# A change to a kernel

A Trainium2 kernel in Tile for eight cores. Each change is traced through the code before it is run; then its result is given, and at the end why.

## The inputs

From the reference program:

~~~python
kernel_name = 'mk_flamingo_gated_d1_seqx_r4_c3582e'
~~~

The reference program's inputs, by name, type and shape, before any split over the cores:

~~~text
x: bfloat16 [16, 256, 512]
ctx_1024: bfloat16 [16, 256, 256]
fside_BxSx2_0: bfloat16 [16, 256, 2]
g_xattn: bfloat16 [1]
g_ffn: bfloat16 [1]
L0_xattn_Wq: bfloat16 [512, 512]
L0_xattn_Wkv: bfloat16 [256, 1024]
L0_xattn_Wout: bfloat16 [512, 512]
L0_xattn_bout: bfloat16 [512]
L0_ffn_gate_w: bfloat16 [512, 8]
L0_ffn_up_w: bfloat16 [512, 2048]
L0_ffn_down_w: bfloat16 [2048, 512]
L0_ffn_expert_weight: bfloat16 [512, 512]
L0_ffn_ln_gamma: bfloat16 [512]
L0_ffn_ln_beta: bfloat16 [512]
~~~

## The kernel

This version passes the check below. Lines that stand in the diff are not repeated here, as marked.

~~~python
import numpy as np
import ml_dtypes
import concourse.bass as bass
from concourse import mybir
# ... lines 5 to 16 stand in the diff
        "x": (m, None, None),
        "ctx_1024": (m, None, None),
# ... lines 19 to 60 stand in the diff
    with ExitStack() as st:
        P1 = st.enter_context(tc.tile_pool(name="one", bufs=1))
        PW = st.enter_context(tc.tile_pool(name="work", bufs=2))
        PP = st.enter_context(tc.tile_pool(name="probs", bufs=4))
        PS_L = st.enter_context(tc.tile_pool(name="psl", bufs=2, space=bass.MemoryType.PSUM))
        PS_M = st.enter_context(tc.tile_pool(name="psm", bufs=3, space=bass.MemoryType.PSUM))
        PS_1 = st.enter_context(tc.tile_pool(name="ps1", bufs=1, space=bass.MemoryType.PSUM))
# ... lines 68 to 76 stand in the diff
        wg = P1.tile([128, 4, 8], BF, name="wg")
        wu = [P1.tile([128, 4, 1024], BF, name=f"wu{i}") for i in range(2)]
        wd = [P1.tile([128, 8, 512], BF, name=f"wd{i}") for i in range(2)]
        gx = P1.tile([128, 1], BF, name="gx")
        gf = P1.tile([128, 1], BF, name="gf")
        bo = P1.tile([128, 512], BF, name="bo")
        gam = P1.tile([128, 512], BF, name="gam")
        bet = P1.tile([128, 512], BF, name="bet")
        def bc(ap):
            return ap.unsqueeze(0).to_broadcast([128] + list(ap.shape))
        def rows(ap):
# ... lines 88 to 136 stand in the diff
        xnT2 = P1.tile([128, NB, 4, NTOK], BF, name="xnT2")
        ysend = P1.tile([128, NB, 2, 512], BF, name="ysend")
        hT = P1.tile([128, 16, NTOK], BF, name="hT")
        recv = [[P1.tile([128, 8, 512], BF, name=f"recv{b}{t}") for t in range(2)] for b in range(NB)]
        tgx = P1.tile([128, 1], F32, name="tgx")
        tgf = P1.tile([128, 1], F32, name="tgf")
# ... lines 143 to 289 stand in the diff
            lg = [PS_L.tile([128, 2, 2, NTOK], F32, name="lg", tag="lg") for _ in range(2)]
# ... lines 291 to 298 stand in the diff
                nc.scalar.activation(pr[:], lg[jp][:], ACT.Exp, scale=0.25)
                prs.append(pr)
            return prs
        def weigh(b, t, e, prs):
            if e == 0:
                U_ps[b, t] = PS_1.tile([128, 2, 8, 17], F32, name="U", tag="U")
            U = U_ps[b, t]
            for j in range(4):
                hh = 2 * j + e
                for qt in range(2):
                    for kt in range(2):
                        nc.tensor.matmul(U[:, qt, hh, :], prs[j // 2][:, j % 2, kt, qt * 128:(qt + 1) * 128],
                                         Va[:, b, kt, 8 * t + hh, :], start=(kt == 0), stop=(kt == 1),
                                         skip_group_check=True)
            if e == 1:
                R = Rall[:, b, t]
                nc.vector.reciprocal(R, U[:, :, :, 16])
                an = PW.tile([128, 2, 8, 16], BF, name="an")
                nc.vector.tensor_tensor(an[:], U[:, :, :, 0:16], R.unsqueeze(3).to_broadcast([128, 2, 8, 16]), OP.mult)
                an_[b, t] = an
        def attn_T(b, t):
            tp_ = mmtile([128, NTOK], BF, "tpa")
# ... lines 321 to 342 stand in the diff
            for k in range(4):
                nc.tensor.matmul(pg[:], xnT2[:, b, k, tk], wg[:, k, :], start=(k == 0), stop=(k == 3))
            m8 = PW.tile([128, 8], F32, name="m8")
            nc.vector.max(m8[:], pg[:])
            s2 = PW.tile([128, 1], F32, name="s2")
            nc.vector.tensor_tensor(s2[:], m8[:, 0:1], m8[:, 1:2], OP.add)
# ... lines 349 to 358 stand in the diff
                for k in range(4):
# ... lines 360 to 372 stand in the diff
            pd = pd_[b, t]
# ... lines 374 to 472 stand in the diff
~~~

## The check

Each version is built for the chip and then run in the instruction-level simulator with its race detector on. The run must end, and the outputs must be finite and agree with the reference within bounds. A version can fail by a data race, a semaphore race, a deadlock, NaN or inf, wrong values, a read of memory that it has not written, or a refusal by the build. The simulator fills memory that was never written with NaN and refuses most reads of bytes that still belong to an earlier tile. Tile gives a tile its slot at its first write; tiles of one tag take their slots in the order in which the code first writes them, while other ready work may be reordered; a deadlock over slots is found when the kernel is built. The race detector takes semaphore waits and drains, with what follows from them, as order. Queue order serves between TensorE's matmuls and transposes, except in the row-tile case below; on another engine it does not order a compute instruction's write after an earlier compute instruction's read, whatever the distance. It also counts as data races, when nothing orders them, two engines on one PSUM bank and 32-partition quadrant, reads included; two matmuls from different row tiles of one tiling mode into one bank and quadrant; and two Pool instructions in which different Q7 cores both read or both write the same 16 partitions, the cores being counted from each operand's start partition. A wait on an engine's compute instruction covers its earlier compute instructions. Most reads of SBUF or PSUM bytes last written under another tensor's name are refused, padding included.

## Change 1, to the kernel above

~~~diff
--- before.py
+++ after.py
@@ -5,12 +5,16 @@
 from contextlib import ExitStack
 BF = mybir.dt.bfloat16
 F32 = mybir.dt.float32
+I32 = mybir.dt.int32
 ACT = mybir.ActivationFunctionType
 OP = mybir.AluOpType
 ENG = mybir.EngineType
+AX = mybir.AxisListType
 NB = 2
 NTOK = 256
 EPS = 1e-5
+MAGIC = 12582912.0
+LO, HI = 2.0 ** -64, 2.0 ** 64
 def input_shard_spec():
     m = ("core_a", "core_b", "hbm")
     return {
@@ -19,42 +23,23 @@
         "fside_BxSx2_0": (m, None, None),
     }
 def _consts():
-    cols = {}
-    parts = []
-    n = 0
-    def put(name, a):
-        nonlocal n
-        a = np.asarray(a, np.float32)
-        full = np.zeros((128, a.shape[1]), np.float32)
-        full[: a.shape[0]] = a
-        cols[name] = (n, n + a.shape[1])
-        parts.append(full)
-        n += a.shape[1]
+    freq = 10000.0 ** (-np.arange(4) / 4.0) / (2 * np.pi)
+    r = np.arange(16)
+    turns = freq[(r % 8) // 2]
     d = np.arange(128)
-    put("ident", np.eye(128))
-    freq = 10000.0 ** (-np.arange(4) / 4.0)
-    f = np.zeros((2, 128))
-    for i in range(128):
-        r = i % 16
-        f[r // 8, i] = freq[(r % 8) // 2] / (2 * np.pi) * (-1.0 if r % 2 == 0 else 1.0)
-    rows = []
-    rest = f.copy()
-    for _ in range(3):
-        h = rest.astype(ml_dtypes.bfloat16).astype(np.float64)
-        rows.append(h)
-        rest = rest - h
-    fs = np.concatenate(rows + [np.zeros((2, 128))], 0)
-    fc = fs.copy()
-    fc[6, :] = 0.25
-    put("fsin", fs)
-    put("fcos", fc)
     even = ((d // 16) % 2 == 0).astype(np.float32)
-    put("mask", np.stack([even, 1 - even], 1))
-    return np.concatenate(parts, 1).astype(ml_dtypes.bfloat16), cols
+    w = np.zeros((128, 35), np.float32)
+    w[:, 0:16] = turns * np.where(r % 2 == 0, -1.0, 1.0)
+    w[:, 16:32] = turns
+    w[:, 32] = even
+    w[:, 33] = 1 - even
+    w[:, 34] = 1.0
+    ident = np.eye(128).astype(ml_dtypes.bfloat16)
+    return np.concatenate([ident, w.view(ml_dtypes.bfloat16)], 1)
 def kernel(tc, ins, outs):
     nc = tc.nc
     out = outs[0]
-    cdata, cc_ = _consts()
+    cdata = _consts()
     cdram = nc.inline_tensor(cdata, name="consts_d")
     NCOL = cdata.shape[1]
     groups = [list(range(8))]
@@ -68,9 +53,9 @@
         cst = P1.tile([128, NCOL], BF, name="cst")
         x = [P1.tile([128, 2, 512], BF, name=f"x{b}") for b in range(NB)]
         cx = [P1.tile([128, 2, 256], BF, name=f"cx{b}") for b in range(NB)]
-        pos = P1.tile([128, NB, 2, 2], BF, name="pos")
-        wq = P1.tile([128, 4, 512], BF, name="wq")
-        wk = P1.tile([128, 2, 512], BF, name="wk")
+        pos = P1.tile([128, NB * 2, 2], BF, name="pos")
+        wq = [P1.tile([128, 4, 256], BF, name=f"wq{i}") for i in range(2)]
+        wk = [P1.tile([128, 2, 256], BF, name=f"wk{i}") for i in range(2)]
         wv = P1.tile([128, 2, 512], BF, name="wv")
         wo = P1.tile([128, 4, 512], BF, name="wo")
         we = P1.tile([128, 4, 512], BF, name="we")
@@ -88,49 +73,41 @@
             return ap.rearrange("(k p) n -> p k n", p=128)
         ld = nc.sync.dma_start
         kvv = rows(ins["L0_xattn_Wkv"])
+        qv = rows(ins["L0_xattn_Wq"])
+        ld(out=x[0][:], in_=rows(ins["x"][0]))
+        nc.scalar.dma_start(out=pos[:], in_=ins["fside_BxSx2_0"].rearrange("b (t p) d -> p (b t) d", p=128))
+        nc.scalar.dma_start(out=cst[:], in_=cdram[:, :])
         ld(out=cx[0][:], in_=rows(ins["ctx_1024"][0]))
-        ld(out=x[0][:], in_=rows(ins["x"][0]))
-        nc.scalar.dma_start(out=pos[:], in_=ins["fside_BxSx2_0"].rearrange("b (t p) d -> p b t d", p=128))
-        nc.scalar.dma_start(out=cst[:], in_=cdram[:, :])
-        ld(out=wk[:], in_=kvv[:, :, 0:512])
-        ld(out=wq[:], in_=rows(ins["L0_xattn_Wq"]))
+        ld(out=wk[0][:], in_=kvv[:, :, 0:256])
+        ld(out=wq[0][:], in_=qv[:, :, 0:256])
         ld(out=wv[:], in_=kvv[:, :, 512:1024])
+        ld(out=wk[1][:], in_=kvv[:, :, 256:512])
+        ld(out=wq[1][:], in_=qv[:, :, 256:512])
+        ld(out=x[1][:], in_=rows(ins["x"][1]))
         ld(out=cx[1][:], in_=rows(ins["ctx_1024"][1]))
-        ld(out=x[1][:], in_=rows(ins["x"][1]))
         ld(out=gx[:], in_=bc(ins["g_xattn"][:]))
+        ld(out=gf[:], in_=bc(ins["g_ffn"][:]))
         ld(out=bo[:], in_=bc(ins["L0_xattn_bout"][:]))
         ld(out=wo[:], in_=rows(ins["L0_xattn_Wout"]))
-        ld(out=wg[:], in_=rows(ins["L0_ffn_gate_w"]))
-        ld(out=we[:], in_=rows(ins["L0_ffn_expert_weight"]))
         upv = rows(ins["L0_ffn_up_w"])
         dnv = rows(ins["L0_ffn_down_w"])
         for i in range(2):
             ld(out=wu[i][:], in_=upv[:, :, i * 1024:(i + 1) * 1024])
-        ld(out=gf[:], in_=bc(ins["g_ffn"][:]))
+        ld(out=wg[:], in_=rows(ins["L0_ffn_gate_w"]))
+        ld(out=we[:], in_=rows(ins["L0_ffn_expert_weight"]))
         ld(out=gam[:], in_=bc(ins["L0_ffn_ln_gamma"][:]))
         ld(out=bet[:], in_=bc(ins["L0_ffn_ln_beta"][:]))
         for i in range(2):
             ld(out=wd[i][:], in_=dnv[:, 8 * i:8 * i + 8])
-        def C(name):
-            a, b = cc_[name]
-            return cst[:, a:b]
-        ident = C("ident")
-        maskf = P1.tile([128, 2], F32, name="maskf")
-        mhalf = P1.tile([128, 8], F32, name="mhalf")
-        nc.gpsimd.memset(mhalf[:], -0.5)
-        pos8 = P1.tile([128, NB, 2, 8], BF, name="pos8")
-        nc.gpsimd.memset(pos8[:], 1.0)
+        ident = cst[:, 0:128]
+        cf = cst[:, 128:NCOL].bitcast(F32)
+        maskf = cf[:, 32:34]
+        onesf = cf[:, 34:35]
         Va = P1.tile([128, NB, 2, 32, 17], BF, name="Va")
-        nc.gpsimd.memset(Va[:, :, :, :, 16:17], 1.0)
-        wqs = P1.tile([128, 4, 512], BF, name="wqs")
-        wks = P1.tile([128, 2, 512], BF, name="wks")
-        sint = P1.tile([128, NB, NTOK], BF, name="sint")
-        cost = P1.tile([128, NB, NTOK], BF, name="cost")
-        posT = P1.tile([8, NB * NTOK], BF, name="posT")
-        MAGIC = 12582912.0
+        tabs = P1.tile([128, NB, 2, NTOK], BF, name="tabs")
         xnT = P1.tile([128, NB, 4, NTOK], BF, name="xnT")
         cT = P1.tile([128, NB, 2, NTOK], BF, name="cT")
-        QT = P1.tile([128, NB, 4, NTOK], BF, name="QT")
+        KQ = P1.tile([128, NB, 4, 2, NTOK], BF, name="KQ")
         KM = P1.tile([128, NB, 4, 2, NTOK], BF, name="KM")
         aT = P1.tile([128, NB, 4, NTOK], BF, name="aT")
         x2 = P1.tile([128, NB, 2, 512], F32, name="x2")
@@ -143,147 +120,95 @@
         gamt = P1.tile([128, 512], BF, name="gamt")
         bett = P1.tile([128, 512], F32, name="bett")
         bot = P1.tile([128, 512], F32, name="bot")
+        Rall = P1.tile([128, NB, 4, 2, 8], F32, name="Rall")
+        mhalf = P1.tile([128, 8], F32, name="mhalf")
+        junk = P1.tile([128, 8], F32, name="junk")
         vcopy = nc.vector.tensor_copy
+        SHUF = [i ^ 1 for i in range(32)]
         def acopy(o, i):
             nc.scalar.activation(o, i, ACT.Copy)
         def mmtile(shape, dt, name):
             return PS_M.tile(shape, dt, name=name, tag="mm")
-        def swap(dst, src):
-            for c in range(2):
-                nc.gpsimd.tensor_copy(dst.rearrange("p k (i c) -> p k i c", c=2)[:, :, :, c],
-                                      src.rearrange("p k (i c) -> p k i c", c=2)[:, :, :, 1 - c])
-        def tables():
-            for i in range(3):
-                vcopy(pos8[:, :, :, 2 * i:2 * i + 2], pos[:])
-            pp = mmtile([8, NB, 2, 128], BF, "pp")
-            for b in range(NB):
-                for t in range(2):
-                    nc.tensor.transpose(pp[:, b, t, :], pos8[:, b, t, :], ident)
-            vcopy(posT[:], pp[:].rearrange("p b t c -> p (b t c)"))
-            for fn, tab in (("fcos", cost), ("fsin", sint)):
-                tp = mmtile([128, NB * NTOK], F32, "tp")
-                nc.tensor.matmul(tp[:], C(fn)[0:8, :], posT[:], start=True, stop=True)
-                rn = PW.tile([128, NB * NTOK], F32, name="rn", tag="fw")
-                nc.vector.tensor_scalar(rn[:], tp[:], MAGIC, MAGIC, OP.add, OP.subtract)
-                rr = PW.tile([128, NB * NTOK], F32, name="rr", tag="fy")
-                nc.vector.tensor_tensor(rr[:], tp[:], rn[:], OP.subtract)
-                nc.scalar.activation(tab[:].rearrange("p b n -> p (b n)"), rr[:], ACT.Sin, scale=6.2831845)
-        def layernorm_stats(src, nt, tag):
-            st_ = PW.tile([128, nt, 6], F32, name="st", tag=tag + "st")
-            mv = PW.tile([128, nt, 2], F32, name="mv", tag=tag + "mv")
-            for t in range(nt):
-                nc.vector.bn_stats(st_[:, t, :], src(t))
-                nc.vector.bn_aggr(mv[:, t, :], st_[:, t, :])
-            ve = PW.tile([128, nt], F32, name="ve", tag=tag + "ve")
-            rs = PW.tile([128, nt], F32, name="rs", tag=tag + "rs")
-            nc.gpsimd.tensor_scalar(ve[:], mv[:, :, 1], EPS, None, OP.add)
-            nc.gpsimd.tensor_tensor(rs[:], ve[:], mhalf[:, 0:nt], OP.pow)
+        def stats(src):
+            s_ = PW.tile([128, 6], F32, name="st", tag="st", bufs=4)
+            mv = PW.tile([128, 2], F32, name="mv", tag="mv", bufs=6)
+            nc.vector.bn_stats(s_[:], src)
+            nc.vector.bn_aggr(mv[:], s_[:])
+            ve = PW.tile([128, 1], F32, name="ve", tag="ve", bufs=4)
+            rs = PW.tile([128, 1], F32, name="rs", tag="rs", bufs=6)
+            nc.gpsimd.tensor_scalar(ve[:], mv[:, 1:2], EPS, None, OP.add)
+            nc.gpsimd.tensor_tensor(rs[:], ve[:], mhalf[:, 0:1], OP.pow)
             return mv, rs
+        fr = {}
+        def x_stats(b, t):
+            fr[b, t] = stats(x[b][:, t, :])
+        def x_norm(b, t):
+            mv, rs = fr[b, t]
+            xn = PW.tile([128, 512], BF, name="xn", bufs=3)
+            nc.vector.tensor_scalar(xn[:], x[b][:, t, :], mv[:, 0:1], rs[:, 0:1], OP.subtract, OP.mult)
+            fr[b, t] = xn
         def transposes(dst, src, n, cp):
             tp_ = mmtile([128, n, 128], BF, "tp_")
             for k in range(n):
                 nc.tensor.transpose(tp_[:, k, :], src[:, k * 128:(k + 1) * 128], ident)
             cp(dst, tp_[:])
+        def x_front(b, t):
+            transposes(xnT[:, b, :, t * 128:(t + 1) * 128], fr[b, t], 4, vcopy)
         def ctx_front(b):
             tp_ = mmtile([128, 2, NTOK], BF, "tpc")
             for t in range(2):
                 for k in range(2):
                     nc.tensor.transpose(tp_[:, k, t * 128:(t + 1) * 128], cx[b][:, t, k * 128:(k + 1) * 128], ident)
             acopy(cT[:, b], tp_[:])
-        fr = {}
-        def x_stats(b):
-            mv, rs = layernorm_stats(lambda t: x[b][:, t, :], 2, "l1")
-            fr[b] = []
-            for t in range(2):
-                xn = PW.tile([128, 512], BF, name="xn")
-                nc.vector.tensor_scalar(xn[:], x[b][:, t, :], mv[:, t, 0:1], rs[:, t:t + 1], OP.subtract, OP.mult)
-                fr[b].append(xn)
-        def x_front(b, t):
-            transposes(xnT[:, b, :, t * 128:(t + 1) * 128], fr[b][t], 4, vcopy)
-        def rope(wa, wb, nk, rhs, b, t):
-            pr = mmtile([128, 2, NTOK], F32, "pr")
-            for w_, o in ((wa, 0), (wb, 1)):
+        turns = P1.tile([128, 2 * NB, 2, 16], F32, name="turns")
+        trig = P1.tile([128, 2 * NB, 2, 16], BF, name="trig")
+        def angles1():
+            n = 2 * NB
+            for f in range(2):
+                nc.vector.tensor_tensor(
+                    turns[:, :, f, :].rearrange("p n (a e) -> p n a e", a=2),
+                    pos[:].unsqueeze(3).to_broadcast([128, n, 2, 8]),
+                    cf[:, 16 * f:16 * f + 16].rearrange("p (a e) -> p a e", a=2).unsqueeze(1).to_broadcast([128, n, 2, 8]),
+                    OP.mult)
+            nc.vector.tensor_scalar(turns[:, :, 1, :], turns[:, :, 1, :], 0.25, None, OP.add)
+        def angles2():
+            rn = PW.tile([128, 2 * NB, 2, 16], F32, name="rn", tag="rn", bufs=1)
+            nc.vector.tensor_scalar(rn[:], turns[:], MAGIC, MAGIC, OP.add, OP.subtract)
+            nc.vector.tensor_tensor(turns[:], turns[:], rn[:], OP.subtract)
+            nc.scalar.activation(trig[:], turns[:], ACT.Sin, scale=6.2831845)
+        def tables(b):
+            tp = mmtile([128, 2, NTOK], F32, "tp")
+            for f in range(2):
+                for t in range(2):
+                    nc.tensor.matmul(tp[:, f, t * 128:(t + 1) * 128],
+                                     trig[:, 2 * b + t, f, :].unsqueeze(1).to_broadcast([128, 8, 16]),
+                                     ident, start=True, stop=True)
+            acopy(tabs[:, b], tp[:])
+        def proj(b, t, lo, hi):
+            n = hi - lo
+            pr = mmtile([128, n, NTOK], F32, "pr")
+            for o in range(lo, hi):
+                w, rhs, nk = ((wk, cT, 2), (wq, xnT, 4))[o]
                 for k in range(nk):
-                    nc.tensor.matmul(pr[:, o, :], w_[:, k, t * 128:(t + 1) * 128], rhs[:, b, k, :],
+                    nc.tensor.matmul(pr[:, o - lo, :], w[t // 2][:, k, (t % 2) * 128:(t % 2 + 1) * 128], rhs[:, b, k, :],
                                      start=(k == 0), stop=(k == nk - 1))
-            t1 = PW.tile([128, NTOK], BF, name="t1")
-            t2 = PW.tile([128, NTOK], BF, name="t2")
-            nc.vector.tensor_tensor(t1[:], pr[:, 0, :], cost[:, b, :], OP.mult)
-            nc.vector.tensor_tensor(t2[:], pr[:, 1, :], sint[:, b, :], OP.mult)
-            return t1, t2
-        def k_proj(b, t):
-            t1, t2 = rope(wk, wks, 2, cT, b, t)
-            kk = PW.tile([128, NTOK], BF, name="kk")
-            nc.vector.tensor_tensor(kk[:], t1[:], t2[:], OP.add)
-            for e in range(2):
-                nc.vector.tensor_scalar(KM[:, b, t, e, :], kk[:], maskf[:, e:e + 1], None, OP.mult)
-        def q_proj(b, t):
-            t1, t2 = rope(wq, wqs, 4, xnT, b, t)
-            nc.vector.tensor_tensor(QT[:, b, t, :], t1[:], t2[:], OP.add)
+            raw = PW.tile([128, 2, NTOK], BF, name="raw")
+            acopy(raw[:, lo:hi], pr[:])
+            sh = PW.tile([128, 2, NTOK], BF, name="sh")
+            nc.vector.stream_shuffle(sh[:, lo:hi], raw[:, lo:hi], SHUF)
+            def tab(i):
+                return tabs[:, b, i, :].unsqueeze(1).to_broadcast([128, n, NTOK])
+            nc.vector.tensor_tensor(raw[:, lo:hi], raw[:, lo:hi], tab(1), OP.mult)
+            nc.vector.tensor_tensor(sh[:, lo:hi], sh[:, lo:hi], tab(0), OP.mult)
+            nc.vector.tensor_tensor(KQ[:, b, t, lo:hi], raw[:, lo:hi], sh[:, lo:hi], OP.add)
+            if lo == 0:
+                nc.vector.tensor_scalar(KM[:, b, t, 0, :], KQ[:, b, t, 0, :], maskf[:, 0:1], None, OP.mult)
+                nc.gpsimd.tensor_scalar(KM[:, b, t, 1, :], KQ[:, b, t, 0, :], maskf[:, 1:2], None, OP.mult)
         def v_proj(b, kt):
             pv = mmtile([128, 512], F32, "pv")
             for k in range(2):
                 nc.tensor.matmul(pv[:], cT[:, b, k, kt * 128:(kt + 1) * 128], wv[:, k, :], start=(k == 0), stop=(k == 1))
             acopy(Va[:, b, kt, :, 0:16], pv[:].rearrange("p (h c) -> p h c", c=16))
-        Rall = P1.tile([128, NB, 4, 2, 8], F32, name="Rall")
-        ones1 = P1.tile([128, 1], BF, name="ones1")
-        nc.gpsimd.memset(ones1[:], 1.0)
-        LO, HI = 2.0 ** -64, 2.0 ** 64
-        def guard_flag(b):
-            Rb = Rall[:, b].rearrange("p t q h -> p (t q h)")
-            c = PW.tile([128, 64], F32, name="gc")
-            nc.vector.tensor_scalar(c[:], Rb, LO, HI, OP.max, OP.min)
-            bad = PW.tile([128, 64], BF, name="gbad")
-            bs = PW.tile([128, 1], F32, name="gbs")
-            nc.vector.scalar_tensor_tensor(bad[:], c[:], 1.0, Rb, OP.mult, OP.not_equal, accum_out=bs[:])
-            bb = PW.tile([128, 1], BF, name="gbb")
-            vcopy(bb[:], bs[:])
-            pf = mmtile([1, 1], F32, "pf")
-            nc.tensor.matmul(pf[:], bb[:], ones1[:], start=True, stop=True)
-            fl = PW.tile([1, 1], mybir.dt.int32, name="gfl")
-            vcopy(fl[:], pf[:])
-            return fl
-        def guard(b, fl):
-            rv = nc.values_load(fl[0:1, 0:1], engines=(ENG.PE, ENG.Activation, ENG.DVE, ENG.Pool, ENG.SP), min_val=0, max_val=8192)
-            with tc.If(rv > 0):
-                with tc.For_i(0, 4, 1) as t:
-                    qf = PW.tile([128, NTOK], BF, name="qf", tag="qf")
-                    vcopy(qf[:], QT[:, b, bass.ds(t, 1), :].rearrange("p o n -> p (o n)"))
-                    kf = PW.tile([128, 2, NTOK], BF, name="kf", tag="kf")
-                    vcopy(kf[:], KM[:, b, bass.ds(t, 1), :, :].rearrange("p o e n -> p (o e) n"))
-                    vf = PW.tile([128, 2, 8, 17], BF, name="vf", tag="vf")
-                    vcopy(vf[:], Va[:, b, :, bass.ds(t * 8, 8), :])
-                    for qt in range(2):
-                        qs = slice(qt * 128, qt * 128 + 128)
-                        U = mmtile([128, 8, 17], F32, "Uf")
-                        for hh in range(8):
-                            j, e = hh // 2, hh % 2
-                            r = slice(32 * j, 32 * j + 32)
-                            ps = mmtile([128, NTOK], F32, "fs")
-                            nc.tensor.matmul(ps[:], qf[r, qs], kf[r, e, :],
-                                             start=True, stop=True, tile_position=(32 * j, 0))
-                            mx = PW.tile([128, 1], F32, name="fmx")
-                            nc.vector.tensor_reduce(mx[:], ps[:], mybir.AxisListType.X, OP.max)
-                            nm = PW.tile([128, 1], F32, name="fnm")
-                            nc.vector.tensor_scalar(nm[:], mx[:], -0.25, None, OP.mult)
-                            pr = PW.tile([128, NTOK], BF, name="fpr", tag="fpr")
-                            nc.scalar.activation(pr[:], ps[:], ACT.Exp, bias=nm[:], scale=0.25)
-                            pt = mmtile([128, 2, 128], BF, "fpt")
-                            for kt in range(2):
-                                nc.tensor.transpose(pt[:, kt, :], pr[:, kt * 128:kt * 128 + 128], ident)
-                            ptc = PW.tile([128, 2, 128], BF, name="fptc", tag="fptc")
-                            vcopy(ptc[:], pt[:])
-                            for kt in range(2):
-                                nc.tensor.matmul(U[:, hh, :], ptc[:, kt, :],
-                                                 vf[:, kt, hh, :],
-                                                 start=(kt == 0), stop=(kt == 1), skip_group_check=True)
-                        R = PW.tile([128, 8], F32, name="fR")
-                        nc.vector.reciprocal(R[:], U[:, :, 16])
-                        an = PW.tile([128, 8, 16], BF, name="fan")
-                        nc.vector.tensor_tensor(an[:], U[:, :, 0:16], R[:].unsqueeze(2).to_broadcast([128, 8, 16]), OP.mult)
-                        tp_ = mmtile([128, 128], BF, "ftp")
-                        nc.tensor.transpose(tp_[:], an[:].rearrange("p h c -> p (h c)"), ident)
-                        vcopy(aT[:, b, bass.ds(t, 1), qs].rearrange('p o n -> p (o n)'), tp_[:])
         U_ps = {}
         an_ = {}
         def scores(b, t, e):
@@ -291,8 +216,8 @@
             for kt in range(2):
                 for j in range(4):
                     r = slice(32 * j, 32 * j + 32)
-                    nc.tensor.matmul(lg[j // 2][:, j % 2, kt, :], KM[r, b, t, e, kt * 128:(kt + 1) * 128], QT[r, b, t, :],
-                                     start=True, stop=True, tile_position=(32 * j, 0))
+                    nc.tensor.matmul(lg[j // 2][:, j % 2, kt, :], KM[r, b, t, e, kt * 128:(kt + 1) * 128],
+                                     KQ[r, b, t, 1, :], start=True, stop=True, tile_position=(32 * j, 0))
             prs = []
             for jp in range(2):
                 pr = PP.tile([128, 2, 2, NTOK], BF, name="pr_", tag="P")
@@ -321,22 +246,77 @@
             for qt in range(2):
                 nc.tensor.transpose(tp_[:, qt * 128:(qt + 1) * 128], an_[b, t][:, qt].rearrange("p h c -> p (h c)"), ident)
             vcopy(aT[:, b, t, :], tp_[:])
-        def prep(b):
-            for t in range(2):
-                nc.gpsimd.tensor_tensor(x2[:, b, t, :], x[b][:, t, :], bot[:], OP.add)
+        flags = {}
+        def flag(b):
+            Rb = Rall[:, b].rearrange("p t q h -> p (t q h)")
+            c = PW.tile([128, 64], F32, name="gc", bufs=1)
+            nc.vector.tensor_scalar(c[:], Rb, LO, HI, OP.max, OP.min)
+            bad = PW.tile([128, 64], F32, name="gbad", bufs=1)
+            bs = PW.tile([128, 1], F32, name="gbs")
+            nc.vector.scalar_tensor_tensor(bad[:], c[:], 1.0, Rb, OP.mult, OP.not_equal, accum_out=bs[:])
+            flags[b] = bs
+        def flag2(b):
+            pf = mmtile([1, 1], F32, "pf")
+            nc.tensor.matmul(pf[:], flags[b][:], onesf, start=True, stop=True)
+            fl = PW.tile([1, 1], I32, name="gfl")
+            vcopy(fl[:], pf[:])
+            flags[b] = fl
+        def guard(b):
+            rv = nc.values_load(flags[b][0:1, 0:1], engines=(ENG.PE, ENG.Activation, ENG.DVE, ENG.Pool, ENG.SP),
+                                min_val=0, max_val=8192)
+            with tc.If(rv > 0):
+                with tc.For_i(0, 4, 1) as t:
+                    qf = PW.tile([128, NTOK], BF, name="qf", bufs=1)
+                    vcopy(qf[:], KQ[:, b, bass.ds(t, 1), 1, :].rearrange("p o n -> p (o n)"))
+                    kf = PW.tile([128, 2, NTOK], BF, name="kf", bufs=1)
+                    vcopy(kf[:], KM[:, b, bass.ds(t, 1), :, :].rearrange("p o e n -> p (o e) n"))
+                    vf = PW.tile([128, 2, 8, 17], BF, name="vf", bufs=1)
+                    vcopy(vf[:], Va[:, b, :, bass.ds(t * 8, 8), :])
+                    for qt in range(2):
+                        qs = slice(qt * 128, qt * 128 + 128)
+                        U = mmtile([128, 8, 17], F32, "Uf")
+                        for hh in range(8):
+                            j, e = hh // 2, hh % 2
+                            r = slice(32 * j, 32 * j + 32)
+                            ps = mmtile([128, NTOK], F32, "fs")
+                            nc.tensor.matmul(ps[:], qf[r, qs], kf[r, e, :], start=True, stop=True, tile_position=(32 * j, 0))
+                            mx = PW.tile([128, 1], F32, name="fmx")
+                            nc.vector.tensor_reduce(mx[:], ps[:], AX.X, OP.max)
+                            nm = PW.tile([128, 1], F32, name="fnm")
+                            nc.vector.tensor_scalar(nm[:], mx[:], -0.25, None, OP.mult)
+                            pr = PW.tile([128, NTOK], BF, name="fpr")
+                            nc.scalar.activation(pr[:], ps[:], ACT.Exp, bias=nm[:], scale=0.25)
+                            pt = mmtile([128, 2, 128], BF, "fpt")
+                            for kt in range(2):
+                                nc.tensor.transpose(pt[:, kt, :], pr[:, kt * 128:kt * 128 + 128], ident)
+                            ptc = PW.tile([128, 2, 128], BF, name="fptc")
+                            vcopy(ptc[:], pt[:])
+                            for kt in range(2):
+                                nc.tensor.matmul(U[:, hh, :], ptc[:, kt, :], vf[:, kt, hh, :],
+                                                 start=(kt == 0), stop=(kt == 1), skip_group_check=True)
+                        R = PW.tile([128, 8], F32, name="fR")
+                        nc.vector.reciprocal(R[:], U[:, :, 16])
+                        an = PW.tile([128, 8, 16], BF, name="fan")
+                        nc.vector.tensor_tensor(an[:], U[:, :, 0:16], R[:].unsqueeze(2).to_broadcast([128, 8, 16]), OP.mult)
+                        tp_ = mmtile([128, 128], BF, "ftp")
+                        nc.tensor.transpose(tp_[:], an[:].rearrange("p h c -> p (h c)"), ident)
+                        vcopy(aT[:, b, bass.ds(t, 1), qs].rearrange("p o n -> p (o n)"), tp_[:])
         def out_proj(b, t):
             po = mmtile([128, 512], F32, "po")
             for k in range(4):
                 nc.tensor.matmul(po[:], aT[:, b, k, t * 128:(t + 1) * 128], wo[:, k, :], start=(k == 0), stop=(k == 3))
             nc.vector.scalar_tensor_tensor(x2[:, b, t, :], po[:], tgx[:, 0:1], x2[:, b, t, :], OP.mult, OP.add)
-            mv, rs = layernorm_stats(lambda _: x2[:, b, t, :], 1, "l2")
+            fr[b, t] = stats(x2[:, b, t, :])
+        def norm2(b, t):
+            mv, rs = fr[b, t]
             xn = PW.tile([128, 512], BF, name="xn2")
-            nc.vector.tensor_scalar(xn[:], x2[:, b, t, :], mv[:, 0, 0:1], rs[:, 0:1], OP.subtract, OP.mult)
+            nc.vector.tensor_scalar(xn[:], x2[:, b, t, :], mv[:, 0:1], rs[:, 0:1], OP.subtract, OP.mult)
             fr[b, t] = xn
         def mid(b, t):
             transposes(xnT2[:, b, :, t * 128:(t + 1) * 128], fr[b, t], 4, vcopy)
             nc.gpsimd.tensor_tensor(x2[:, b, t, :], x2[:, b, t, :], bett[:], OP.add)
         Es = {}
+        pd_ = {}
         def expert(b, t):
             tk = slice(t * 128, (t + 1) * 128)
             pg = mmtile([128, 8], F32, "pg")
@@ -349,10 +329,10 @@
             pe = mmtile([128, 512], F32, "pe")
             for k in range(4):
                 nc.tensor.matmul(pe[:], xnT2[:, b, k, tk], we[:, k, :], start=(k == 0), stop=(k == 3))
-            es = PW.tile([128, 512], F32, name="es", tag="fw")
+            es = PW.tile([128, 512], F32, name="es", tag="es")
             nc.scalar.activation(es[:], pe[:], ACT.Copy, scale=s2[:, 0:1])
             Es[b, t] = es
-        def up(b, m2):
+        def up(b, m2, on_act):
             ph = mmtile([128, 2, NTOK], F32, "ph")
             for mm in range(2):
                 m = 2 * m2 + mm
@@ -360,13 +340,11 @@
                     nc.tensor.matmul(ph[:, mm, :], wu[m // 8][:, k, (m % 8) * 128:(m % 8 + 1) * 128], xnT2[:, b, k, :],
                                      start=(k == 0), stop=(k == 3))
             r = PW.tile([128, 2, NTOK], BF, name="r")
-            if b == 0:
+            if on_act:
+                nc.scalar.activation(r[:], ph[:], ACT.Relu)
+            else:
                 nc.vector.tensor_scalar(r[:], ph[:], 0.0, None, OP.max)
-                nc.gpsimd.tensor_tensor(hT[:, 2 * m2:2 * m2 + 2, :], r[:], r[:], OP.mult)
-            else:
-                nc.scalar.activation(r[:], ph[:], ACT.Relu)
-                nc.vector.tensor_tensor(hT[:, 2 * m2:2 * m2 + 2, :], r[:], r[:], OP.mult)
-        pd_ = {}
+            nc.vector.tensor_tensor(hT[:, 2 * m2:2 * m2 + 2, :], r[:], r[:], OP.mult)
         def down(b, t, part):
             if part == 0:
                 pd_[b, t] = mmtile([128, 512], F32, "pd")
@@ -374,99 +352,117 @@
             for k in range(8 * part, 8 * part + 8):
                 nc.tensor.matmul(pd[:], hT[:, k, t * 128:(t + 1) * 128], wd[k // 8][:, k % 8, :],
                                  start=(k == 0), stop=(k == 15))
-            if part == 0:
-                return
+        def last(b, t):
             y = PW.tile([128, 512], F32, name="y", tag="fy")
-            nc.vector.tensor_tensor(y[:], pd[:], Es[b, t][:], OP.add)
-            mv, rs = layernorm_stats(lambda _: y[:], 1, "l3")
-            yn = PW.tile([128, 512], BF, name="yn")
-            nc.vector.tensor_scalar(yn[:], y[:], mv[:, 0, 0:1], rs[:, 0:1], OP.subtract, OP.mult)
-            y2 = PW.tile([128, 512], BF, name="y2")
-            nc.vector.tensor_tensor(y2[:], yn[:], gamt[:], OP.mult)
-            nc.vector.tensor_tensor(ysend[:, b, t, :], y2[:], x2[:, b, t, :], OP.add)
-        def send(b, t):
+            nc.vector.tensor_tensor(y[:], pd_[b, t][:], Es[b, t][:], OP.add)
+            mv, rs = stats(y[:])
+            nc.vector.scalar_tensor_tensor(y[:], y[:], mv[:, 0:1], gamt[:], OP.subtract, OP.mult)
+            nc.vector.scalar_tensor_tensor(ysend[:, b, t, :], y[:], rs[:, 0:1], x2[:, b, t, :], OP.mult, OP.add)
+        def send(cc, b, t):
             rv = recv[b][t]
-            with tc.collective(replica_groups=groups, shared_outs=[rv[:]], sems=1) as cc:
-                (rs_,) = cc.sems
-                inc = cc.remote_dma_broadcast_einops(rv[:], ysend[:, b, t, :], remote_sem=rs_, repeat="R p f -> S p R f")
-                cc.wait_inc(rs_, inc, acquire=[rv[:]])
+            s_ = cc.sems[2 * b + t]
+            inc = cc.remote_dma_broadcast_einops(rv[:], ysend[:, b, t, :], remote_sem=s_, repeat="R p f -> S p R f")
+            cc.wait_inc(s_, inc, acquire=[rv[:]])
             ov = out.rearrange("(r b) (t p) d -> b t p r d", b=NB, p=128)
             nc.sync.dma_start(out=ov[b, t], in_=rv[:])
-        with tc.manual_schedule(engines={ENG.PE}):
-            swap(wks[:], wk[:])
-            swap(wqs[:], wq[:])
-            vcopy(maskf[:], C("mask"))
-            tables()
+        L = lambda f, *a: (lambda: f(*a))
+        def prep(i):
+            if i == 0:
+                nc.scalar.activation(tgx[:], gx[:], ACT.Tanh)
+                nc.scalar.activation(tgf[:], gf[:], ACT.Tanh)
+                nc.gpsimd.tensor_scalar(bot[:], bo[:], tgx[:, 0:1], None, OP.mult)
+            elif i == 1:
+                nc.gpsimd.tensor_scalar(gamt[:], gam[:], tgf[:, 0:1], None, OP.mult)
+                nc.gpsimd.tensor_scalar(bett[:], bet[:], tgf[:, 0:1], None, OP.mult)
+            else:
+                b = i - 2
+                for t in range(2):
+                    nc.gpsimd.tensor_tensor(x2[:, b, t, :], x[b][:, t, :], bot[:], OP.add)
+        def attention(b, fill):
+            prev = None
+            for s in range(8):
+                t, e = s // 2, s % 2
+                prs = scores(b, t, e)
+                if prev is not None:
+                    weigh(b, *prev)
+                for f in fill[s]:
+                    f()
+                if prev is not None and prev[1] == 1:
+                    attn_T(b, prev[0])
+                prev = (t, e, prs)
+            weigh(b, *prev)
+        with tc.manual_schedule(engines={ENG.PE, ENG.DVE, ENG.Activation, ENG.Pool}):
+            nc.gpsimd.memset(mhalf[:], -0.5)
+            nc.gpsimd.memset(junk[:], 1.0)
+            nc.gpsimd.tensor_tensor(junk[:, 0:1], junk[:, 0:1], mhalf[:, 0:1], OP.pow)
+            nc.gpsimd.memset(Va[:, :, :, :, 16:17], 1.0)
+            nc.scalar.activation(junk[:, 1:2], mhalf[:, 0:1], ACT.Sin)
+            x_stats(0, 0)
+            angles1()
+            x_stats(0, 1)
+            angles2()
+            x_norm(0, 0)
+            x_norm(0, 1)
             ctx_front(0)
-            x_stats(0)
-            k_proj(0, 0)
+            nc.scalar.activation(junk[:, 2:3], mhalf[:, 1:2], ACT.Exp)
+            tables(0)
+            proj(0, 0, 0, 1)
             x_front(0, 0)
             x_front(0, 1)
-            q_proj(0, 0)
-            nc.scalar.activation(tgx[:], gx[:], ACT.Tanh)
-            nc.scalar.activation(tgf[:], gf[:], ACT.Tanh)
-            nc.gpsimd.tensor_scalar(bot[:], bo[:], tgx[:, 0:1], None, OP.mult)
-            prep(0)
-            nc.gpsimd.tensor_scalar(gamt[:], gam[:], tgf[:, 0:1], None, OP.mult)
-            nc.gpsimd.tensor_scalar(bett[:], bet[:], tgf[:, 0:1], None, OP.mult)
-            prep(1)
-            def attention(b, fill):
-                prev = None
-                for s in range(8):
-                    t, e = s // 2, s % 2
-                    prs = scores(b, t, e)
-                    if prev is not None:
-                        weigh(b, *prev)
-                    for f in fill[s]:
-                        f()
-                    if prev is not None and prev[1] == 1:
-                        attn_T(b, prev[0])
-                    prev = (t, e, prs)
-                weigh(b, *prev)
-            L = lambda f, *a: (lambda: f(*a))
+            proj(0, 0, 1, 2)
             fill0 = [
-                [L(v_proj, 0, 0), L(v_proj, 0, 1), L(k_proj, 0, 1)],
-                [L(q_proj, 0, 1), L(ctx_front, 1)],
-                [L(k_proj, 0, 2), L(x_stats, 1), L(q_proj, 0, 2)],
-                [L(k_proj, 0, 3), L(q_proj, 0, 3)],
-                [L(x_front, 1, 0), L(x_front, 1, 1), L(k_proj, 1, 0)],
-                [L(q_proj, 1, 0), L(v_proj, 1, 0), L(v_proj, 1, 1)],
-                [L(k_proj, 1, 1), L(q_proj, 1, 1)],
-                [L(k_proj, 1, 2), L(q_proj, 1, 2)],
+                [L(v_proj, 0, 0), L(v_proj, 0, 1), L(proj, 0, 1, 0, 2)],
+                [L(proj, 0, 2, 0, 2), L(x_stats, 1, 0), L(ctx_front, 1), L(tables, 1), L(x_stats, 1, 1)],
+                [L(prep, 0), L(proj, 0, 3, 0, 2), L(x_norm, 1, 0), L(x_norm, 1, 1)],
+                [L(x_front, 1, 0), L(x_front, 1, 1), L(v_proj, 1, 0)],
+                [L(proj, 1, 0, 0, 2), L(prep, 2), L(v_proj, 1, 1)],
+                [L(proj, 1, 1, 0, 2)],
+                [L(proj, 1, 2, 0, 2), L(prep, 1)],
+                [L(proj, 1, 3, 0, 2), L(prep, 3)],
             ]
             attention(0, fill0)
-            FL = []
             fill1 = [
-                [L(attn_T, 0, 3), L(k_proj, 1, 3), L(q_proj, 1, 3), lambda: FL.append(guard_flag(0))],
-                [lambda: guard(0, FL[0]), L(out_proj, 0, 0), L(out_proj, 0, 1)],
-                [L(mid, 0, 0), L(mid, 0, 1), L(up, 0, 0)],
-                [L(up, 0, 1), L(up, 0, 2)],
-                [L(up, 0, 3), L(up, 0, 4)],
-                [L(up, 0, 5), L(up, 0, 6)],
-                [L(up, 0, 7), L(expert, 0, 0)],
+                [L(flag, 0), L(attn_T, 0, 3), L(flag2, 0)],
+                [L(guard, 0), L(out_proj, 0, 0), L(out_proj, 0, 1)],
+                [L(norm2, 0, 0), L(norm2, 0, 1), L(mid, 0, 0), L(mid, 0, 1), L(up, 0, 0, 1)],
+                [L(up, 0, 1, 0), L(up, 0, 2, 1)],
+                [L(up, 0, 3, 0), L(up, 0, 4, 1)],
+                [L(up, 0, 5, 0), L(up, 0, 6, 1)],
+                [L(up, 0, 7, 0), L(expert, 0, 0)],
                 [L(expert, 0, 1)],
             ]
             attention(1, fill1)
+            flag(1)
+            down(0, 0, 0)
             attn_T(1, 3)
-            FL.append(guard_flag(1))
-            guard(1, FL[1])
-            down(0, 0, 0)
+            flag2(1)
             down(0, 0, 1)
-            send(0, 0)
-            out_proj(1, 0)
-            out_proj(1, 1)
-            down(0, 1, 0)
-            down(0, 1, 1)
-            send(0, 1)
-            mid(1, 0)
-            mid(1, 1)
-            for m2 in range(8):
-                up(1, m2)
-            expert(1, 0)
-            expert(1, 1)
-            down(1, 0, 0)
-            down(1, 0, 1)
-            send(1, 0)
-            down(1, 1, 0)
-            down(1, 1, 1)
-            send(1, 1)
+            last(0, 0)
+            guard(1)
+            with tc.collective(replica_groups=groups, shared_outs=[recv[b][t][:] for b in range(NB) for t in range(2)],
+                               sems=4) as cc:
+                out_proj(1, 0)
+                out_proj(1, 1)
+                down(0, 1, 0)
+                norm2(1, 0)
+                norm2(1, 1)
+                send(cc, 0, 0)
+                down(0, 1, 1)
+                last(0, 1)
+                mid(1, 0)
+                mid(1, 1)
+                for m2 in range(4):
+                    up(1, m2, 1)
+                send(cc, 0, 1)
+                for m2 in range(4, 8):
+                    up(1, m2, 1)
+                expert(1, 0)
+                expert(1, 1)
+                down(1, 0, 0)
+                down(1, 0, 1)
+                last(1, 0)
+                send(cc, 1, 0)
+                down(1, 1, 0)
+                down(1, 1, 1)
+                last(1, 1)
+                send(cc, 1, 1)
~~~

### Trace

1. The hunks, in order.
- Constants: `_consts` returns 128 bf16 identity columns and a `[128,35]` fp32 table viewed as 70 bf16 columns.
- Loads: `wq` and `wk` become two halves each; `pos` becomes `[128,4,2]`; the DMA order moves.
- Tiles: `sint`, `cost`, `posT`, `wqs`, `wks` go; `tabs`, `KQ`, `turns`, `trig`, `junk` come.
- Rope: weight swapping is replaced by `stream_shuffle`; `tables` uses four matmuls.
- Layernorm: `stats` works on one row tile, with tags `st`, `mv`, `ve`, `rs`.
- Guard: the flag splits into `flag` and `flag2`, with an fp32 matmul.
- Tail: `last` is fused, and one collective with `sems=4` replaces four.
- Order: `manual_schedule` now covers PE, DVE, Activation and Pool.

2. Constants. 128 + 70 gives `NCOL` = 198. `cst[:, 128:NCOL].bitcast(F32)` starts at byte 256, a multiple of 4, and holds 35 fp32. Columns 32:34 are the masks and 34 is the ones column. All bytes come from one DMA into `cst`, under that name. Could the low halves read as bf16 be NaN? No compute instruction reads those columns as bf16. Likely closed.

3. Angles. `pos` with `unsqueeze(3)` broadcasts to `[128,4,2,8]`, and the 16 frequencies viewed as (2,8) match it. Row r therefore takes position r//8 and frequency (r%8)//2, as the removed code did. f = 0 carries the sign -1 for even r, and f = 1 gets +0.25 turn. After `MAGIC` rounding, |turn| ≤ 0.5, and 0.5 × 6.2831845 = 3.14159225 stays below pi. Values agree.

4. `tables`. The stationary operand is `trig[:, 2*b+t, f, :]` repeated 8 times, so M = 128; the moving operand is `ident`. The output at (m, n) is trig[n, m%16], the transposed table. The tile is 2 × 256 × 4 = 2048 bytes, one bank. Four groups start in it, each a single matmul. By the Trainium skill's PSUM page, `first_mm` clears bits and keeps data, and nothing accumulates afterwards, so the earlier quarters survive. `tabs[:, b]` then has sin at 0 and cos at 1.

5. `proj`. For (0,0,0,1), `pr` is `[128,1,256]` and only `raw[:, 0:1]` is written and read. For (0,0,1,2), the index `o - lo` is 0 and slot 1 is used throughout. For (b,t,0,2), the K group closes before the Q group starts in the same bank, so nothing is lost. Weight indices: t = 0 takes half 0 columns 0:128; t = 3 takes half 1 columns 128:256. The shuffle i^1 stays within a 32-partition quadrant, and exchanges the pair that `swap` exchanged in columns. raw·cos + shuffled·signed sin is the same rotation. One added bf16 rounding of `raw` is small beside the existing bf16 products. `raw` is multiplied in place only after the shuffle read it; both are DVE accesses that Tile tracks.

6. Masks. DVE writes `KM[..., 0, :]` and Pool writes `KM[..., 1, :]`, both from SBUF `KQ`. Pool touches no PSUM here. The fp32 mask pointer is `[128,1]`. Legal.

7. Are tables and projections written before use under fixed order? `tables(0)` precedes `proj(0,0,...)`. `proj(0,1)` is in fill 0 and is needed at step 2; `proj(0,3)` is in fill 2, needed at step 6. For b = 1, `ctx_front` and `tables(1)` are in fill 1, `x_norm` in 2, `x_front` in 3, `proj(1,0..3)` in 4 to 7. `prep(0)` makes `bot` in fill 2 before `prep(2)` in fill 4; `prep(3)` is in fill 7, before `out_proj(1,0)`. No read comes first.

8. Slots, the main risk when four engines keep program order. A cycle needs a first write that waits for a release later in the code.
- `mm`, three slots: `down(0,0,0)` holds one; `attn_T(1,3)` and `flag2(1)` take and release others; `last(0,0)` reads pd before `guard(1)`, whose `Uf`, `fs`, `fpt` need three. Later `down(0,1,0)` holds one until `last(0,1)`; `mid` comes after it.
- `P`, four slots: two tiles per `scores`; `weigh` of the previous step precedes the next `scores`.
- `xn`, three: the fourth, `x_norm(1,1)`, needs slot one, released by `x_front(0,0)` earlier.
- `mv` and `rs`, six: the seventh, in `last(0,0)`, replaces `x_stats(0,0)`, long consumed.
- `es`, two: `expert(1,0)` follows `last(0,0)`, the reader of slot one.
- `xn2`, two: both tiles are written, then both read by `mid`.
No cycle appears.

9. PSUM space: `lg` uses two slots of 4096 bytes, four banks; `mm` three; `U` 1088 bytes, one. Eight in total. In `scores` each j has its own bank, since `[2,256]` fp32 is 2048 bytes; different row tiles do not share a bank.

10. Flag. `bs` is the fp32 accumulator, and `onesf` is fp32, both `[128,1]`; the product is `[1,1]`, at most 8192, matching `max_val`. `flag(0)` runs after `weigh(0,3,1)` has filled `Rall[:, 0]`. `guard(0)` writes `aT` before `out_proj(0,*)` reads it.

11. Tail values. `last` forms (y - mean)·gamt, then times rs plus `x2`, where `mid` has already added `bett`. That equals the former sequence. `hT` is rewritten by `up(1,0,1)` only after `down(0,1,1)`, and Tile orders that write after the matmul reads.

12. Collective. `s_ = cc.sems[2 * b + t]` gives 0,1,2,3, each with one broadcast and one wait, so no increment meets another wait. `acquire=[rv[:]]` precedes the store of `rv`. Can a core wait before its peers can send? Each core issues its broadcast for (b,t) ahead of the wait for (b,t), and the broadcast depends only on earlier work, so no ring of cores forms. The store now sits inside the context, after its acquire; the printed lines show no conflict. How the helper lowers its waits is not shown.

13. Operand forms. `stream_shuffle` on bf16 with a middle dimension, and a step-0 stationary pattern, are the least familiar; the skill's SBUF page admits later element steps along a partition, and both patterns keep dim 0 as the partition. Space: removed tables and swapped weights roughly offset the growth from `QT` to `KQ`.

14. Forecast: no fault was found. The riskiest new access is the `mm` slot held by pd across `flag2(1)`, closed by `last(0, 0)` standing before `guard(1)`. Remaining doubt lies in builder acceptance of the new operand forms and in the single long collective. A pass is expected.

Verdict before the run: it passes the check (chance of passing: 73 in 100).

### Result

The version was refused by the build.

~~~text
AssertionError: matmul: the stationary operand (lhsT) lowers to [[128, 128], [0, 8], [1, 16]], which must be a [K, M] pattern with exactly one free dimension (got 3 dims including the partition dim); slice or rearrange lhsT so its free dims merge (the compiler back end: "RHS AP can only have one free dimension")
~~~

## Trying a fix

The build refuses a matmul whose lhsT lowers to [[128, 128], [0, 8], [1, 16]]. In `tables`, `trig[:, 2 * b + t, f, :]` gives 16 columns, and `.unsqueeze(1).to_broadcast([128, 8, 16])` adds a dim of step 0 and count 8. The row step 4 * 2 * 16 = 128 matches the message. A step of 0 and a step of 1 cannot merge, and a stationary operand may have only one free dim. The change brought in this line. A repair can supply 128 stored adjacent columns holding the 16 values eight times. The Sin activation in `angles2` can write them, since its input may repeat; nothing else reads `trig`. The other printed stationary operands have one free dim, so no second place needs mending.

~~~diff
--- before.py
+++ after.py
@@ -162,5 +162,5 @@
             acopy(cT[:, b], tp_[:])
         turns = P1.tile([128, 2 * NB, 2, 16], F32, name="turns")
-        trig = P1.tile([128, 2 * NB, 2, 16], BF, name="trig")
+        trig = P1.tile([128, 2 * NB, 2, 128], BF, name="trig")
         def angles1():
             n = 2 * NB
@@ -176,5 +176,7 @@
             nc.vector.tensor_scalar(rn[:], turns[:], MAGIC, MAGIC, OP.add, OP.subtract)
             nc.vector.tensor_tensor(turns[:], turns[:], rn[:], OP.subtract)
-            nc.scalar.activation(trig[:], turns[:], ACT.Sin, scale=6.2831845)
+            nc.scalar.activation(trig[:].rearrange("p n f (r c) -> p (n f) r c", c=16),
+                                 turns[:].rearrange("p n f c -> p (n f) c").unsqueeze(2).to_broadcast([128, 4 * NB, 8, 16]),
+                                 ACT.Sin, scale=6.2831845)
         def tables(b):
             tp = mmtile([128, 2, NTOK], F32, "tp")
@@ -182,5 +184,5 @@
                 for t in range(2):
                     nc.tensor.matmul(tp[:, f, t * 128:(t + 1) * 128],
-                                     trig[:, 2 * b + t, f, :].unsqueeze(1).to_broadcast([128, 8, 16]),
+                                     trig[:, 2 * b + t, f, :],
                                      ident, start=True, stop=True)
             acopy(tabs[:, b], tp[:])
~~~

Each stationary operand is now 128 adjacent columns, and column 16r + c holds the same sine as before, so the tables keep their values. `trig` grows from 256 to 2048 bytes a partition; the printed tiles sum to roughly 190 KB against about 208 KiB. The activation uses three free dims. The refusal came before `proj`, `flag2` and the collective were built, so `stream_shuffle` and the single collective may still hide a fault. Chance of passing: 76 in 100.

The patched version passed the check.

The run confirms that the patched version builds and passes, so neither `stream_shuffle` nor the single collective hid a fault that the check finds; it was not run on a chip. The patch cures the fault and adds no order. It gives up 1792 bytes a partition, and the Sin activation writes 1024 elements a partition where it wrote 128. The printed code shows no other place to mend.

## Why change 1 failed

The rule comes from the build's message: a stationary operand must lower to one partition dimension and exactly one free dimension. Two free dimensions merge only if the outer step equals the inner count times the inner step, which a repeat over a contiguous run does not meet. Before the change `tables` passed `C(fn)[0:8, :]`, a plain column slice of `cst` with one free dimension.

On a chip. The build refuses this version, so no program exists and nothing reaches a chip.

The trace in hindsight. Step 4 described the deciding operand, "repeated 8 times, so M = 128", and checked the values of its product and the PSUM bank they land in, not the operand's form. Step 13 named "a step-0 stationary pattern" as among the least familiar, then accepted it because the SBUF page allows later element steps along a partition. That page speaks of where partitions come from, not of how many free dimensions a stationary operand may have. The patched version keeps the repeat, but as the input of a ScalarE activation, which the build accepts.

To carry over. When a change gives a matmul a broadcast or rearranged stationary operand, write out its [step, count] pairs and check that the free dimensions merge into one. A step of 0 over a contiguous run does not merge.
